# A change to a kernel

A Trainium2 kernel in Tile. Each change is traced through the code before it is run; then its result is given, and at the end why.

## The inputs

From the reference program:

~~~python
kernel_name = 'mk_gps_d2_gnn_r64_a6e6fc'
~~~

The reference program's inputs, by name, type and shape:

~~~text
x: float32 [1024, 512]
src: int32 [16384]
dst: int32 [16384]
edge_weight: float32 [16384]
L0_gnn_weight: float32 [512, 512]
L0_mix_ln1_g: float32 [2, 512]
L0_mix_ln1_b: float32 [2, 512]
L0_mix_ln2_g: float32 [2, 512]
L0_mix_ln2_b: float32 [2, 512]
L0_mix_Wq: float32 [2, 512, 512]
L0_mix_bq: float32 [2, 512]
L0_mix_Wk: float32 [2, 512, 512]
L0_mix_bk: float32 [2, 512]
L0_mix_Wv: float32 [2, 512, 512]
L0_mix_bv: float32 [2, 512]
L0_mix_Wo: float32 [2, 512, 512]
L0_mix_bo: float32 [2, 512]
L0_mix_proj: float32 [2, 256, 64]
L0_mix_W1: float32 [2, 512, 2048]
L0_mix_b1: float32 [2, 2048]
L0_mix_W2: float32 [2, 2048, 512]
L0_mix_b2: float32 [2, 512]
L0_ffn_wg: float32 [512, 8]
L0_ffn_bg: float32 [8]
L0_ffn_w1: float32 [8, 512, 1024]
L0_ffn_w3: float32 [8, 512, 1024]
L0_ffn_w2: float32 [8, 1024, 512]
L1_gnn_fc_w: float32 [512, 512]
L1_gnn_fc_b: float32 [512]
L1_gnn_w1_1: float32 [512, 512]
L1_gnn_w2_1: float32 [512, 512]
L1_gnn_b_1: float32 [512]
L1_gnn_w1_2: float32 [512, 512]
L1_gnn_w2_2: float32 [512, 512]
L1_gnn_b_2: float32 [512]
L1_mix_W_v: float32 [512, 512]
L1_mix_W_theta: float32 [512, 512]
L1_ffn_Wa: float32 [3, 160, 160]
L1_ffn_ba: float32 [3, 160]
L1_ffn_Ws: float32 [3, 160, 160]
L1_ffn_bs: float32 [3, 160]
~~~

## The kernel

This version passes the check below. Parts that the changes do not touch are left out, as marked.

~~~python
import itertools
import math
from contextlib import ExitStack
import concourse.bass as bass
import concourse.tile as tile
from concourse import mybir
from concourse._compat import with_exitstack
from concourse.masks import make_identity, make_lower_triangular, make_upper_triangular
F32 = mybir.dt.float32
BF = mybir.dt.bfloat16
F16 = mybir.dt.float16
I32 = mybir.dt.int32
AF = mybir.ActivationFunctionType
OP = mybir.AluOpType
AX = mybir.AxisListType
P = 128
N = 1024
D = 512
NT = N // P
KD = D // P
NE = 16384
NCHK = NE // P
NB = NT * NT
SCHK = (NE + NB * (P - 1)) // P
# ... lines 25 to 31 left out
MT = (2 * N + E * (P - 1)) // P
# ... lines 33 to 38 left out
def tile_kernel(
# ... lines 40 to 71 left out
    pb: bass.AP,
    pb2: bass.AP,
    out: bass.AP,
):
    nc = tc.nc
    const = ctx.enter_context(tc.tile_pool(name="const", bufs=1))
    small = ctx.enter_context(tc.tile_pool(name="small", bufs=2))
    wpool = ctx.enter_context(tc.tile_pool(name="w", bufs=6))
    main = ctx.enter_context(tc.tile_pool(name="main", bufs=1))
    psum = ctx.enter_context(tc.tile_pool(name="psum", bufs=8, space=bass.MemoryType.PSUM))
    dram = ctx.enter_context(tc.tile_pool(name="dram", bufs=1, space=bass.MemoryType.DRAM))
    RINGS = {"ps": 2, "pd": 2, "pe": 2, "pb": 2}
    def bank_of(ring):
        return psum.tile([P, 512], F32, name=ring, tag=ring, bufs=RINGS[ring])
    turn = itertools.cycle(("ps", "pd", "pe"))
    def bank():
        return bank_of(next(turn))
    def bank2():
        return bank_of("pb")
    def zipped(*streams):
        todo = []
        for k, st in enumerate(streams):
            total, at = sum(c for c, _ in st) or 1, 0
            for n, (c, f) in enumerate(st):
                todo.append(((at + c / 2) / total, k, n, f))
                at += c
        for _, _, _, f in sorted(todo, key=lambda e: e[:3]):
            f()
    def load_w(ap, queue=nc.sync):
        w = wpool.tile([P, KD, D], F32, name="w", tag="w")
        queue.dma_start(out=w, in_=ap.rearrange("(k p) o -> p k o", p=P))
        return w
    def row_bc(i):
        r = small.tile([P, D], F32, name="row", tag="row", bufs=3)
# ... lines 106 to 110 left out
    xc = main.tile([P, NT, D], F32, name="xc", tag="tok")
# ... lines 112 to 119 left out
    ones = const.tile([P, P], F32, name="ones")
    nc.vector.memset(ones, 1.0)
    root = small.tile([P, 1], F32, name="root", bufs=1)
    nc.scalar.activation(root, ones[:, 0:1], AF.Sqrt)
# ... lines 124 to 129 left out
    iota = srt.tile([P, 1, P], BF, name="iota")
    nc.gpsimd.iota(iota, pattern=[[0, 1], [1, P]], base=0, channel_multiplier=0,
                   allow_small_or_imprecise_dtypes=True)
    ones_bf = srt.tile([P, P], BF, name="ones_bf")
    nc.vector.memset(ones_bf, 1.0)
    tri_bf = srt.tile([P, P], BF, name="tri_bf")
    nc.vector.tensor_copy(tri_bf, tri)
    low_bf = srt.tile([P, P], BF, name="low_bf")
    make_lower_triangular(nc, low_bf, 1.0, diag=False)
    nc.vector.memset(low_bf[0:1, :], float(P))
    blk_i = srt.tile([1, 2 * P], I32, name="blk_i")
    scat_stack = ExitStack()
    scp = scat_stack.enter_context(tc.tile_pool(name="scat", bufs=1, side="right"))
    pos_e = scp.tile([P, NCHK], I32, name="pos_e")
    rec = scp.tile([P, NCHK, 4], F32, name="rec")
    row_stack, ln_stack = ExitStack(), ExitStack()
    yp = row_stack.enter_context(tc.tile_pool(name="rows", bufs=5, side="right"))
    lnp = ln_stack.enter_context(tc.tile_pool(name="turned", bufs=1))
# ... lines 148 to 154 left out
    def ln_scale(xt, tiles=range(NT), pinned=False):
# ... lines 156 to 164 left out
        nc.vector.tensor_scalar(sd[:, 0:n], mv[:, t0:t0 + n, 1], EPS, None, op0=OP.add)
# ... lines 166 to 169 left out
    def normalize(o, xt, mv, rs, t):
        nc.vector.tensor_scalar(o, xt[:, t, :], mv[:, t, 0:1], rs[:, t:t + 1],
                                op0=OP.subtract, op1=OP.mult)
    def transpose_half(dstT, tiles, half, gain=None, shift=None, ring=None):
        for k in range(KD):
            ps = bank() if ring is None else bank_of(ring[k % len(ring)])
            for j in range(4):
                nc.tensor.transpose(ps[:, j * P:(j + 1) * P], tiles[j][:, k * P:(k + 1) * P], ident)
            o = dstT[:, k, half * 512:(half + 1) * 512]
            if gain is None:
                nc.scalar.copy(o, ps)
            else:
                nc.scalar.activation(o, ps, AF.Identity, bias=shift[:, k:k + 1], scale=gain[:, k:k + 1])
    def turned_norm(c_gain, c_shift):
        yT = lnp.tile([P, KD, N], F32, name="yT", tag="yT")
        ys = {}
        def norm(tiles):
# ... lines 187 to 190 left out
        def turn(half):
            transpose_half(yT, [ys[half * 4 + j] for j in range(4)], half,
                           col[:, c_gain:c_gain + 4], col[:, c_shift:c_shift + 4])
        return yT, norm, turn
    def linear(ps, xT, w, t, start=True, stop=True):
        for k in range(KD):
            nc.tensor.matmul(ps, xT[:, k, t * P:(t + 1) * P], w[:, k, :],
                             start=start and k == 0, stop=stop and k == KD - 1)
    def linear_T(ps, xT, w, m, half):
        for k in range(KD):
            nc.tensor.matmul(ps, w[:, k, m * P:(m + 1) * P], xT[:, k, half * 512:(half + 1) * 512],
                             start=k == 0, stop=k == KD - 1)
    h_dram = dram.tile([N, D], F32, name="h_dram")
    xs_dram = dram.tile([MT * P, D], F32, name="xs_dram")
    rec_dram = dram.tile([P * SCHK, 4], F32, name="rec_dram")
    c_dram = dram.tile([N, N], F32, name="c_dram")
    ys_dram = dram.tile([MT * P, D], F32, name="ys_dram")
    h_rows = h_dram.rearrange("(t p) d -> p t d", p=P)
    wz = wpool.tile([P, KD, D], F32, name="wz", tag="w")
# ... lines 210 to 212 left out
    xnT = lnp.tile([P, KD, N], F32, name="xnT", tag="yT")
    def norm_T(t):
        mv, rs = ln_scale(xc, [t], pinned=True)
        normalize(xc[:, t, :], xc, mv, rs, t)
        ps = bank2()
# ... lines 218 to 221 left out
        nc.scalar.copy(xnT[:, :, t * P:(t + 1) * P], ps.rearrange("p (k n) -> p k n", k=KD))
    def features(t):
        ps = bank()
        linear(ps, xnT, gw, t)
        hs = yp.tile([P, D], F32, name="hrow", tag="y")
        nc.scalar.copy(hs, ps)
        nc.sync.dma_start(out=h_rows[:, t, :], in_=hs)
# ... lines 229 to 245 left out
    def sort_edges(sp):
        src_i = sp.tile([P, NCHK], I32, name="src_i")
        nc.scalar.dma_start(out=src_i, in_=src)
        dst_i = sp.tile([P, NCHK], I32, name="dst_i")
# ... lines 250 to 252 left out
        st = sp.tile([P, NCHK], I32, name="st_i")
        dt = sp.tile([P, NCHK], I32, name="dt_i")
        sl = sp.tile([P, NCHK], I32, name="sl_i")
# ... lines 256 to 261 left out
        bk = sp.tile([P, NCHK], BF, name="bk")
        nc.vector.scalar_tensor_tensor(bk, st, float(NT), dt, op0=OP.mult, op1=OP.add)
        yield
        ind = sp.tile([P, NB, NCHK], BF, name="ind")
        ps = bank2()
# ... lines 267 to 269 left out
        for b0 in range(0, NB, 8):
            for b in range(b0, b0 + 8):
                nc.vector.tensor_scalar(ind[:, b, :], bk, float(b), None, op0=OP.is_equal)
# ... lines 273 to 276 left out
        cc = sp.tile([P, NB], BF, name="cc")
        nc.vector.tensor_copy(cc, ps[:, 0:NB])
        yield
        ps = bank2()
        nc.tensor.matmul(ps[:, 0:NB], ones_bf, cc, start=True, stop=True)
        til = sp.tile([P, NB], F32, name="til_e")
        nc.vector.tensor_scalar(til, ps[:, 0:NB], 1.0 / P, (P - 1.0) / P - 0.5 + 0.5 / P,
                                op0=OP.mult, op1=OP.add)
        nc.vector.tensor_scalar(til, til, 8388608.0, None, op0=OP.add)
        nc.vector.tensor_scalar(til, til, -8388608.0, None, op0=OP.add)
# ... lines 287 to 316 left out
        nc.vector.scalar_tensor_tensor(pos_e, dt, float(SCHK), st, op0=OP.mult, op1=OP.add)
# ... lines 318 to 324 left out
        nc.vector.tensor_reduce(bid, past, AX.X, OP.add)
        yield
        ps = bank2()
# ... lines 328 to 330 left out
    def scatter_edges(cs):
        for c in cs:
# ... lines 333 to 335 left out
    def build_blocks(bp, AC):
# ... lines 337 to 339 left out
        wb = bp.tile([P, SCHK], BF, name="w_b", bufs=1)
# ... lines 341 to 345 left out
        def one_hots(g):
            os = bp.tile([P, GRP, P], BF, name="os", bufs=3)
            od = bp.tile([P, GRP, P], BF, name="od", bufs=3)
# ... lines 349 to 353 left out
        def weighted(g, os):
            ow = bp.tile([P, GRP, 3, P], BF, name="ow", bufs=2)
            for j in range(GRP):
                for b in range(3):
                    nc.scalar.activation(ow[:, j, b, :], os[:, j, :], AF.Copy, scale=w3[:, b, g + j:g + j + 1])
            return ow
        def blocks(g, os, od, ow):
            _, at = nc.values_load_multi_w_load_instructions(
                blk_i[0:1, g:g + GRP], engines=[mybir.EngineType.DVE], min_val=0, max_val=NB - 1,
# ... lines 363 to 387 left out
    for i in range(2):
        with tc.tile_pool(name="attn", bufs=2) as ap:
            wk, wq, wv, wo = w_first if i == 0 else [load_w(a[i]) for a in (Wk, Wq, Wv, Wo)]
            yT, _, turn_y = following
            oT = ap.tile([P, KD, N], F32, name="oT", bufs=1)
            va = ap.tile([P, NT, D], F32, name="va", bufs=1)
            bv, bo = rows_first if i == 0 else [row_bc(r + i) for r in (R_BV, R_BO)]
            kept = [{} for _ in range(HEADS // 2)]
            def values(t):
                ps = bank()
                linear(ps, yT, wv, t)
                nc.vector.tensor_add(va[:, t, :], ps, bv)
            def project(pr, key):
                w, cb = (wk, C_BK) if key else (wq, C_BQ)
                a = ap.tile([P, N], F32, name="kT" if key else "qT", bufs=1 if key else 2)
                def half_(half):
                    ps = bank_of("ps")
                    linear_T(ps, yT, w, pr, half)
                    nc.scalar.activation(a[:, half * 512:(half + 1) * 512], ps, AF.Identity,
                                         bias=col[:, cb + 4 * i + pr:cb + 4 * i + pr + 1])
                def squares():
                    sq = ap.tile([P, N], F32, name="sq", bufs=1)
                    nc.scalar.activation(sq, a, AF.Square)
                    kept[pr]["sq"] = sq
                def norms():
                    sq = kept[pr]["sq"]
                    ps = bank_of("ps")
                    for q in range(2):
                        nc.tensor.matmul(ps[32 * q:32 * q + 32, :], blk, sq[:, q * 512:(q + 1) * 512],
                                         start=True, stop=True)
                    nc.scalar.copy(sq[0:64, 0:512], ps[0:64, :])
                def turned():
                    sq = kept[pr]["sq"]
                    pt = bank_of("pb")
                    for j in range(4):
                        nc.tensor.transpose(pt[:, 64 * j:64 * j + 64], sq[0:64, j * P:(j + 1) * P],
# ... lines 424 to 429 left out
                return ([(3.5, lambda: half_(0)), (3.5, lambda: half_(1))], [(0.1, squares)],
                        [(0.9, norms), (0.4, turned)])
            def dots(a, t, ring):
                pss = [bank_of(ring) for _ in range(2)]
                for b in range(2):
                    for h in range(2):
                        r = slice(h * DH, (h + 1) * DH)
# ... lines 437 to 440 left out
            def key_features(pr):
                kds = [ap.tile([P, NT, NBF + 1], F32, name="kd", bufs=3) for _ in range(2)]
# ... lines 443 to 446 left out
                def some(t):
                    for h, ps in enumerate(dots(kept[pr]["kT"], t, "pd")):
                        nc.scalar.copy(kds[h][:, t:t + 2, 0:NBF], ps.rearrange("p (t m) -> p t m", t=2))
                        nc.vector.tensor_reduce(km[:, h, t // 2:t // 2 + 1], ps, AX.X, OP.max)
                def across():
                    k1 = ap.tile([P, 2], F32, name="k1")
                    nc.vector.tensor_reduce(k1, km, AX.X, OP.max)
                    pt = bank_of("pb")
                    nc.tensor.transpose(pt[0:2, 0:P], k1, ident)
                    k2 = ap.tile([2, 1], F32, name="k2")
                    nc.vector.tensor_reduce(k2, pt[0:2, 0:P], AX.X, OP.max)
                    k3 = ap.tile([2, 2], F32, name="k3")
                    nc.vector.tensor_scalar(k3, ident[0:2, 0:2], k2, -NRM, op0=OP.mult, op1=OP.mult)
                    kept[pr]["k3"] = k3
                def finish():
                    pt = bank_of("pb")
                    nc.tensor.matmul(pt[:, 0:2], ones[0:2, :], kept[pr]["k3"], start=True, stop=True)
                    ka = ap.tile([P, 2], F32, name="ka")
                    nc.vector.tensor_copy(ka, pt[:, 0:2])
                    kbs = [ap.tile([P, NT], F32, name="kb") for _ in range(2)]
                    for h in range(2):
                        nc.vector.tensor_scalar(kbs[h], kept[pr]["kn"][:, :, h], -1.0, ka[:, h:h + 1],
                                                op0=OP.mult, op1=OP.add)
                    kept[pr]["kb"] = kbs
                    kept[pr]["ks"] = ap.tile([P, 2, NBF], F32, name="ksum", bufs=1)
                def exps(h, t0):
                    kd, kb = kds[h], kept[pr]["kb"][h]
                    for t in range(t0, t0 + 4):
                        nc.scalar.activation(kd[:, t, 0:NBF], kd[:, t, 0:NBF], AF.Exp,
                                             bias=kb[:, t:t + 1], scale=NRM)
                def total(h):
# ... lines 478 to 482 left out
                    nc.vector.scalar_tensor_tensor(kept[pr]["ks"][:, h], s2[:, 0], NT * KEPS, s2[:, 1],
                                                   op0=OP.add, op1=OP.add)
                def spread():
                    ps = bank_of("ps")
                    nc.tensor.matmul(ps, ones, kept[pr]["ks"].rearrange("p h m -> p (h m)"),
                                     start=True, stop=True)
                    sb = ap.tile([P, 2, NBF], F32, name="ksb")
                    nc.scalar.copy(sb.rearrange("p h m -> p (h m)"), ps)
# ... lines 491 to 494 left out
            def contexts(pr):
                def gather():
                    ps = bank_of("ps")
# ... lines 498 to 503 left out
                    nc.vector.tensor_scalar(sv, ps[:, NBF:NBF + 1], KEPS, None, op0=OP.mult)
                    ct = ap.tile([P, NBF], F32, name="cxT", bufs=1)
                    nc.vector.tensor_scalar(ct, ps[:, 0:NBF], sv, None, op0=OP.add)
                    kept[pr]["cxT"] = ct
                def turn():
                    ct = kept[pr]["cxT"]
                    pt = bank_of("pb")
# ... lines 511 to 516 left out
            def query_features(pr, half):
                qp = ap.tile([P, 4, 512], F32, name="qp")
                kept[pr]["qp", half] = qp
                held = {}
                def first(j):
                    t = half * 4 + j
                    qes = []
                    for h, ps in enumerate(dots(kept[pr]["qT"], t, "pe")):
                        qm = ap.tile([P, 2], F32, name="qm", bufs=4)
                        nc.vector.tensor_reduce(qm, ps.rearrange("p (b m) -> p b m", b=2), AX.X, OP.max)
                        qb = ap.tile([P, 2], F32, name="qb", bufs=4)
                        nc.vector.scalar_tensor_tensor(qb, qm, -NRM, kept[pr]["qn"][:, t:t + 2, h],
                                                       op0=OP.mult, op1=OP.subtract)
                        qe = yp.tile([P, 2, NBF], F32, name="qe", tag="y")
                        for b in range(2):
                            nc.scalar.activation(qe[:, b, :], ps[:, b * NBF:(b + 1) * NBF], AF.Exp,
                                                 bias=qb[:, b:b + 1], scale=NRM)
                        qes.append(qe)
                    held[j] = qes
                def between_(j):
                    for h in range(2):
                        qe = held[j][h]
                        qd = ap.tile([P, 2], F32, name="qd", bufs=4)
                        for b in range(2):
                            junk = ap.tile([P, NBF], F32, name="junk", bufs=1)
                            nc.vector.scalar_tensor_tensor(junk, qe[:, b, :], KEPS, kept[pr]["ksb"][:, h],
                                                           op0=OP.add, op1=OP.mult,
                                                           accum_out=qd[:, b:b + 1])
                        rd = ap.tile([P, 2], F32, name="rd", bufs=4)
                        nc.vector.reciprocal(rd, qd)
                        for b in range(2):
                            nc.vector.tensor_scalar(qe[:, b, :], qe[:, b, :], KEPS, rd[:, b:b + 1],
                                                    op0=OP.add, op1=OP.mult)
                def second(j, h):
                    pt = bank_of("pb")
# ... lines 552 to 556 left out
                    nc.scalar.copy(qp[:, 2 * h:2 * h + 2, j * P:(j + 2) * P],
# ... lines 558 to 561 left out
            def draws(pr, half):
                def some():
                    qp, cx = kept[pr]["qp", half], kept[pr]["cx"]
                    po = bank_of("ps")
                    for m in range(2):
                        for h in range(2):
                            nc.tensor.matmul(po[h * DH:(h + 1) * DH, :], cx[:, m, h * DH:(h + 1) * DH],
                                             qp[:, 2 * h + m, :], start=m == 0, stop=m == 1)
                    nc.scalar.copy(oT[:, pr, half * 512:(half + 1) * 512], po)
                return [(2.0, some)]
            def out_part(t, prs, ring=None):
                ps = bank_of(ring) if ring else bank()
# ... lines 574 to 616 left out
        with tc.tile_pool(name="ffn", bufs=2) as fp, ExitStack() as ctx_e:
# ... lines 618 to 636 left out
            def between():
# ... lines 638 to 641 left out
                for _ in range(min(2, len(clear))):
                    part = clear.pop(0)
                    tc.keep_in_program_order(nc.scalar.activation(
                        part, ones[:, 0:1].to_broadcast([P, NB // 8 * 2 * P]), AF.Copy, scale=0.0))
# ... lines 646 to 649 left out
            for f in range(FF // 512):
                w1 = load_w(W1[i][:, f * 512:(f + 1) * 512])
                w2 = load_w(W2[i][f * 512:(f + 1) * 512, :])
                if i == 1 and f == FF // 512 - 2:
                    for t in range(NT):
                        xr = small.tile([P, D], F32, name="row", tag="row", bufs=3)
                        nc.sync.dma_start(out=xr, in_=x_t[:, t, :])
                        nc.gpsimd.tensor_add(xc[:, t, :], xc[:, t, :], xr)
                if i == 1 and f == FF // 512 - 1:
                    hw = [wpool.tile([P, KD, D], F32, name="hw", tag="w") for _ in range(2)]
                    for a in range(2):
                        nc.sync.dma_start(out=hw[a], in_=h_rows[:, 4 * a:4 * a + 4, :])
                hT = fp.tile([P, 4, N], F32, name="hT")
                for half in range(2):
                    if f == 0 and half == 1:
                        turn_y(1)
                        edges_beside(hT)
                    for m in range(4):
                        c = C_B1 + 16 * i + 4 * f + m
                        ps = bank()
                        linear_T(ps, yT, w1, m, half)
                        nc.scalar.activation(hT[:, m, half * 512:(half + 1) * 512], ps, AF.Gelu,
                                             bias=col[:, c:c + 1])
                        if f or half:
# ... lines 674 to 676 left out
                for t in range(NT):
                    ps = bank()
                    linear(ps, hT, w2, t)
# ... lines 680 to 685 left out
            for _ in build:
                pass
    ln_stack.close()
    keep = ctx.enter_context(tc.tile_pool(name="keep", bufs=1))
    norm = keep.tile([P, NT], F32, name="norm")
    X = xc
    ALPHA = 0.1
    def graph_w(w, layer, c, pinned=False):
        beta = math.log(1.0 / (layer + 1) + 1.0)
        wf = w.rearrange("p k o -> p (k o)")
        ins = nc.vector.tensor_scalar(wf, wf, c * beta, None, op0=OP.mult)
        if pinned:
            tc.keep_in_program_order(ins)
        for k in range(KD):
            b = w[:, k, k * P:(k + 1) * P]
            nc.vector.scalar_tensor_tensor(b, ident, c * (1.0 - beta), b, op0=OP.mult, op1=OP.add)
# ... lines 702 to 704 left out
    def product_steps(fcw, w):
        for m in range(KD + 1):
            ps = bank_of("pd")
# ... lines 708 to 713 left out
            nc.scalar.copy(Fz[:, m, :] if m < KD else rz, ps)
            yield
    with tc.tile_pool(name="route", bufs=1) as mp:
# ... lines 717 to 743 left out
        def turn_tile(t):
# ... lines 745 to 748 left out
            nc.scalar.copy(xTs[t].rearrange("p k n -> p (k n)"), pt)
# ... lines 750 to 754 left out
        def norms():
            ps = bank()
            for u in range(NT):
                nc.tensor.matmul(ps[:, u:u + 1], sums[:, u, :], ones[:, 0:1], start=True, stop=True)
            nc.vector.tensor_scalar(norm, ps[:, 0:NT], 1.0, None, op0=OP.max)
            nc.scalar.activation(norm, norm, AF.Sqrt)
            nc.vector.reciprocal(norm, norm)
        def expert(pool, at):
            ws = []
            for src_w, rows, cs in ((ew1, slice(0, D), slice(0, 512)), (ew3, slice(0, D), slice(0, 512)),
                                    (ew1, slice(0, D), slice(512, FE)), (ew3, slice(0, D), slice(512, FE)),
                                    (ew2, slice(0, 512), slice(0, D)), (ew2, slice(512, FE), slice(0, D))):
                w = pool.tile([P, KD, D], F32, name="w", tag="w")
                nc.sync.dma_start(out=w, in_=src_w[at, rows, cs].rearrange("e (k p) o -> p (e k) o", p=P))
                ws.append(w)
# ... lines 770 to 777 left out
        def filled(n):
            for _ in range(n):
                next(fill, None)
        with edge_stack:
            sums = ep.tile([P, NT, P], F32, name="sums")
            for t in range(NT):
# ... lines 784 to 786 left out
                nc.sync.dma_start(out=c_dram[t * P:(t + 1) * P, :].rearrange("p (u d) -> p u d", d=P),
                                  in_=AC[:, NT * t:NT * (t + 1), 0:P])
                ps = bank()
# ... lines 790 to 793 left out
                mv, rs = ln_scale(X, [t])
                normalize(yn[:, t, :], X, mv, rs, t)
# ... lines 796 to 806 left out
            nc.scalar.activation(t1("warm")[:, 0, :], ones[:, 0:1], AF.Exp)
            logits(NT - 1)
            filled(FILL[2])
        first = expert(wpool, slice(0, 1))
        lm = t1("lm")
        nc.vector.tensor_reduce(lm, lg, AX.X, OP.max)
# ... lines 813 to 815 left out
        nc.vector.tensor_reduce(ls, lg, AX.X, OP.add)
# ... lines 817 to 819 left out
        def pick(ss, tag):
            mx = t1("mx" + tag)
            nc.vector.tensor_reduce(mx, ss, AX.X, OP.max)
# ... lines 823 to 826 left out
            nc.vector.tensor_reduce(first, oh, AX.X, OP.min)
# ... lines 828 to 831 left out
        nc.vector.scalar_tensor_tensor(sc2, oh1, -4.0, sc, op0=OP.mult, op1=OP.add)
# ... lines 833 to 836 left out
        pst = bank()
        nc.tensor.matmul(pst[:, 0:NT * E], ones, sf, start=True, stop=True)
        psr = bank()
# ... lines 840 to 845 left out
        nc.vector.tensor_reduce(til[:, 0, :], tot.rearrange("p t e -> p e t"), AX.X, OP.add)
        nc.vector.tensor_scalar(til, til, 1.0 / P, (P - 1.0) / P - 0.5 + 0.5 / P, op0=OP.mult, op1=OP.add)
        nc.vector.tensor_scalar(til, til, 8388608.0, None, op0=OP.add)
        nc.vector.tensor_scalar(til, til, -8388608.0, 1.0, op0=OP.add, op1=OP.max)
# ... lines 850 to 852 left out
        nc.vector.tensor_reduce(end[:, 0:E], pre, AX.X, OP.add)
        beg = mp.tile([P, 1, E], F32, name="beg")
        nc.vector.tensor_scalar(beg[:, 0, :], end[:, 0:E], float(P), None, op0=OP.mult)
        row = t8("row")
        nc.vector.tensor_add(row, psr[:, 0:NT * E].rearrange("p (t e) -> p t e", e=E),
                             beg.to_broadcast([P, NT, E]))
        nc.vector.tensor_add(row, row, cum)
        pos = keep.tile([P, 2, NT], I32, name="pos")
        afs = []
        for k, oh in enumerate((oh1, oh2)):
            at = t8("at")
            nc.vector.tensor_mul(at, oh, row)
            afs.append(t1("af" + str(k)))
            nc.vector.tensor_reduce(afs[k], at, AX.X, OP.add)
            nc.vector.tensor_copy(pos[:, k, :], afs[k][:, :, 0])
        filled(FILL[3])
        px = bank()
        for t in range(NT):
            oh = mp.tile([P, P], F32, name="oh_x", bufs=NT)
            nc.vector.tensor_scalar(oh, iof, afs[0][:, t, :], None, op0=OP.is_equal)
            nc.vector.scalar_tensor_tensor(oh, iof, afs[1][:, t, :], oh, op0=OP.is_equal, op1=OP.add)
            nc.tensor.matmul(px, oh, yn[:, t, :], start=t == 0, stop=t == NT - 1)
        scat = []
        for t in range(NT):
            for k in range(2):
# ... lines 878 to 883 left out
                scat.append(ins.ins)
# ... lines 885 to 889 left out
        nc.vector.tensor_reduce(te, past, AX.X, OP.add)
        te_i = keep.tile([P, MT], I32, name="te_i")
        nc.vector.tensor_copy(te_i, te)
        nt_i = keep.tile([1, 1], I32, name="nt_i")
        nc.vector.tensor_copy(nt_i, end[0:1, E:E + 1])
        def weight(ss, mx, tag, other=None):
# ... lines 896 to 903 left out
            nc.vector.tensor_scalar(near, near, -1.0, 1.0, op0=OP.mult, op1=OP.add)
# ... lines 905 to 911 left out
            nc.vector.tensor_reduce(m, ex, AX.X, OP.add)
# ... lines 913 to 915 left out
        no1 = t8("no1")
        nc.vector.tensor_scalar(no1, oh1, -1.0, 1.0, op0=OP.mult, op1=OP.add)
        m2 = weight(sc2, mx2, "b", no1)
        filled(KD * (KD + 1))
        edge_rest.close()
        with tc.tile_pool(name="moe", bufs=2) as mp, tc.tile_pool(name="mw", bufs=6) as mw:
            def weights(j):
                e = nc.sync.value_load(te_i[0:1, j:j + 1], min_val=0, max_val=E - 1)
                return expert(wpool if j % 2 == 0 and j < MT_ALWAYS else mw, bass.ds(e, 1))
            def turned_rows(j):
                xs = mp.tile([P, D], F32, name="xs", bufs=3)
                if j == 0:
                    nc.vector.tensor_copy(xs, px)
                else:
                    nc.gpsimd.dma_start(out=xs, in_=xs_dram[j * P:(j + 1) * P, :])
                pt = bank2()
                for k in range(KD):
                    nc.tensor.transpose(pt[:, k * P:(k + 1) * P], xs[:, k * P:(k + 1) * P], ident)
                xT = mp.tile([P, KD, P], F32, name="xT")
                nc.vector.tensor_copy(xT.rearrange("p k n -> p (k n)"), pt)
                return xT
            def hidden(xT, ws, between):
                h = mp.tile([P, FE], F32, name="h")
                for f in range(2):
                    if f == 1:
                        between()
                    pa = bank()
                    for k in range(KD):
                        nc.tensor.matmul(pa, xT[:, k, :], ws[2 * f][:, k, :], start=k == 0, stop=k == KD - 1)
                    pg = bank()
                    for k in range(KD):
                        nc.tensor.matmul(pg, xT[:, k, :], ws[2 * f + 1][:, k, :], start=k == 0, stop=k == KD - 1)
                    ga = mp.tile([P, 512], F32, name="ga")
                    nc.scalar.activation(ga, pa, AF.Gelu)
                    nc.vector.tensor_mul(h[:, f * 512:(f + 1) * 512], pg, ga)
                return h
            def outputs(j, ws, h):
                hT = mp.tile([P, 8, P], F32, name="hT")
                for f in range(2):
                    pt = bank2()
                    for k in range(4):
                        nc.tensor.transpose(pt[:, k * P:(k + 1) * P], h[:, f * 512 + k * P:f * 512 + (k + 1) * P],
                                            ident)
                    o = hT[:, 4 * f:4 * f + 4, :].rearrange("p k n -> p (k n)")
                    if f == 0:
                        nc.scalar.copy(o, pt)
                    else:
                        nc.vector.tensor_copy(o, pt)
                ps = bank()
                for k in range(8):
                    nc.tensor.matmul(ps, hT[:, k, :], ws[4 + k // 4][:, k % 4, :], start=k == 0, stop=k == 7)
                yo = mp.tile([P, D], F32, name="yo")
                nc.scalar.copy(yo, ps)
                nc.gpsimd.dma_start(out=ys_dram[j * P:(j + 1) * P, :], in_=yo)
            def work(tiles, late=None):
                prev, xTs = None, {tiles[0]: turned_rows(tiles[0])}
                def turn_next(j):
                    if 0 < j < tiles[-1]:
                        xTs[j + 1] = turned_rows(j + 1)
                for j in tiles:
                    ws = first if j == 0 else weights(j)
                    if j == 1:
                        outputs(*prev)
                        xTs[1] = turned_rows(1)
                    h = hidden(xTs.pop(j), ws, lambda j=j: turn_next(j))
                    if j > 1 and prev is not None:
                        outputs(*prev)
                    prev = (j, ws, h)
                if late is not None:
                    late()
                outputs(*prev)
            gws = []
            def load_graph():
                gws.extend(load_w(a) for a in (fc_w, w2_1, w2_2))
            work(range(MT_ALWAYS), load_graph)
            fcw = gws[0]
            wb1 = graph_w(gws[1], 0, ALPHA)
            wb2 = graph_w(gws[2], 1, ALPHA)
            rows_g = [row_bc(R_GB1), row_bc(R_GB2)]
            used = nc.values_load(nt_i[0:1, 0:1], min_val=2 * N // P, max_val=MT)
# ... lines 996 to 1003 stand in the diff
                for k in range(KD):
                    nc.tensor.matmul(pss[m], fcw[:, k, m * P:(m + 1) * P], w[:, k, :],
                                     start=k == 0, stop=k == KD - 1)
            pr = bank_of("pb")
            for k in range(KD):
                nc.tensor.matmul(pr, col[:, C_FCB + k:C_FCB + k + 1].to_broadcast([P, P]), w[:, k, :],
                                 start=k == 0, stop=k == KD - 1)
            o = wpool.tile([P, KD, D], F32, name="wf", tag="w")
            for m in range(KD):
                nc.scalar.copy(o[:, m, :], pss[m])
            r = keep.tile([P, D], F32, name="rf", tag="rf", bufs=2)
            nc.scalar.copy(r, pr)
            return o, r
# ... lines 1017 to 1022 stand in the diff
                tiles = range(half * 4, half * 4 + 4)
                gs = []
                for t in tiles:
                    for k, m in ((0, m1), (1, m2)):
                        g = cp.tile([P, D], F32, name="g")
                        nc.gpsimd.indirect_dma_start(
                            out=g, out_offset=None, in_=ys_dram[:, :],
                            in_offset=bass.IndirectOffsetOnAxis(ap=pos[:, k, t:t + 1], axis=0))
                        gs.append((t, m, g))
                for t, m, g in gs:
                    nc.vector.scalar_tensor_tensor(X[:, t, :], g, m[:, t, 0:1], X[:, t, :],
                                                   op0=OP.mult, op1=OP.add)
                mv, rs = ln_scale(X, tiles)
                for t in tiles:
                    normalize(y[:, t, :], X, mv, rs, t)
            nc.gpsimd.tensor_add(r1, r1, rows_g[0])
        F2, r2 = through_fc(wb2)
        nc.gpsimd.tensor_add(r2, r2, rows_g[1])
        wth = load_w(W_thT)
        wv = load_w(W_vT)
        wa2 = graph_w(load_w(w1_2), 1, 1.0 - ALPHA)
        pg = [bank_of(r) for r in ("pd", "pe", "pd", "pe")]
        for half in range(2):
            tiles = range(half * 4, half * 4 + 4)
            transpose_half(xnT, [y[:, t, :] for t in tiles], half, ring=("ps", "pb"))
            for t in tiles:
                for m in range(KD):
                    nc.tensor.matmul(pg[m][:, m * P:D], y[:, t, m * P:(m + 1) * P], y[:, t, m * P:D],
                                     start=t == 0, stop=t == NT - 1)
        def square(name):
            return lp.tile([P, KD, D], F32, name=name, tag="sq", bufs=2)
        G = square("G")
        for m in range(KD):
            nc.scalar.copy(G[:, m, m * P:D], pg[m][:, m * P:D])
        def mirror(ms):
            for m in ms:
                pt = bank2()
                for k in range(m):
                    nc.tensor.transpose(pt[:, k * P:(k + 1) * P], G[:, k, m * P:(m + 1) * P], ident)
# ... lines 1062 to 1076 stand in the diff
                    nc.tensor.matmul(ps, a[:, k, m * P:(m + 1) * P], b[:, k, :], start=k == 0, stop=k == KD - 1)
                nc.scalar.activation(o[:, m, :], ps, AF.Copy, scale=scale)
            return o
        z(0)
        mirror((1, 2))
        z(1)
# ... lines 1083 to 1092 stand in the diff
                             start=k == 0, stop=k == KD - 1)
        vm = lp.tile([P, D], F32, name="yt", bufs=3)
# ... lines 1095 to 1130 stand in the diff
            nc.vector.scalar_tensor_tensor(X[:, t, :], yt, 0.0, X[:, t, :], op0=OP.max, op1=OP.add)
        H = NT // 2
        up = ctx2.enter_context(tc.tile_pool(name="alu", bufs=1))
        wt0 = up.tile([36, 320], F32, name="wt0")
        for g in range(2):
            nc.sync.dma_start(out=wt0[32 * g:32 * g + 4, :], in_=p0T)
        wt1 = up.tile([P, 2, GE], F32, name="wt1")
        nc.sync.dma_start(out=wt1, in_=p1T)
        wt1c = up.tile([64, GE], F32, name="wt1c")
        nc.sync.dma_start(out=wt1c, in_=p1cT)
        wt2 = up.tile([P, 3, 32], F32, name="wt2")
        nc.gpsimd.memset(wt2, 0.0)
        nc.sync.dma_start(out=wt2[:, :, 0:4], in_=p2T)
        bt = up.tile([P, 6], F32, name="bt")
        nc.sync.dma_start(out=bt, in_=pb)
        bt2 = up.tile([P, 1, 4], F32, name="bt2")
        nc.sync.dma_start(out=bt2[:, 0, :], in_=bass.AP(tensor=pb2.tensor, offset=pb2.offset,
                                                          ap=[[0, P], [1, 4]]))
        down = up.tile([P, 4, 16], F32, name="down")
        nc.gpsimd.iota(down, pattern=[[0, 4], [-1, 16]], base=16, channel_multiplier=0,
                       allow_small_or_imprecise_dtypes=True)
        downb = down.rearrange("p g i -> p (g i)")[:, None, :].to_broadcast([P, H, 64])
        i16 = up.tile([P, 1, 1, 16], F32, name="i16")
        nc.gpsimd.iota(i16, pattern=[[0, 1], [0, 1], [1, 16]], base=0, channel_multiplier=0,
                       allow_small_or_imprecise_dtypes=True)
        feat = up.tile([P, H, 36], F32, name="feat")
        nc.gpsimd.memset(feat, 0.0)
        xn = lp.tile([P, NT, P], F32, name="xn", tag="tok", bufs=2)
        up1, dn1 = (up.tile([P, NT], F32, name=n) for n in ("up1", "dn1"))
        hid = ctp.tile([P, 2, 2, 3, 512], F32, name="hid", tag="CT")
        out_t = out.rearrange("(t p) d -> p t d", p=P)
        def adder(half):
            tiles = range(half * H, half * H + H)
            x4, n4 = X[:, half * H:half * H + H, :], xn[:, half * H:half * H + H, :]
            k = {}
            def norms(ts=tiles):
                mv, rs = ln_scale(X, ts)
                for t in ts:
                    nc.vector.tensor_scalar(xn[:, t, :], X[:, t, 0:P], mv[:, t, 0:1], rs[:, t:t + 1],
                                            op0=OP.subtract, op1=OP.mult)
                r = slice(ts[0], ts[0] + len(ts))
                nc.vector.scalar_tensor_tensor(dn1[:, r], mv[:, r, 0], -1.0, rs[:, r], op0=OP.mult, op1=OP.mult)
                nc.vector.tensor_scalar(up1[:, r], rs[:, r], 1.0, None, op0=OP.add)
                for t in ts:
                    nc.scalar.activation(X[:, t, :], X[:, t, :], AF.Identity, bias=dn1[:, t:t + 1],
                                         scale=up1[:, t:t + 1])
            def features():
                gt = up.tile([P, H, 64], F32, name="gt")
                nc.vector.scalar_tensor_tensor(gt, n4[:, :, 16:80], 0.5, downb, op0=OP.is_gt, op1=OP.mult)
                mx = up.tile([P, H, 4], F32, name="mxn")
                nc.vector.tensor_reduce(mx, gt.rearrange("p t (g i) -> p t g i", g=4), AX.X, OP.max)
                nib = up.tile([P, H, 4], F32, name="nib")
                nc.vector.tensor_scalar(nib, mx, -1.0, 16.0, op0=OP.mult, op1=OP.add)
                for pos in range(2):
                    f = feat[:, :, 32 * pos:32 * pos + 4]
                    nc.vector.scalar_tensor_tensor(f[:, :, 0:2], mx[:, :, pos::2], 0.0, nib[:, :, pos::2],
                                                   op0=OP.is_gt, op1=OP.mult)
                    nc.vector.tensor_copy(f[:, :, 2:4], n4[:, :, 105:107])
                ps = bank()
                for j in range(H):
                    nc.tensor.transpose(ps[0:36, j * P:(j + 1) * P], feat[:, j, :], ident)
                gT = up.tile([36, 512], F32, name="gT")
                nc.vector.tensor_copy(gT, ps[0:36, :])
                k["gT"] = gT
            def choices():
                fl = up.tile([P, H, 3], F32, name="fl")
                nc.vector.tensor_scalar(fl, n4[:, :, 0:3], 0.5, None, op0=OP.is_gt)
                sel = up.tile([P, H, 1, 2], F32, name="sel")
                nc.vector.tensor_mul(sel[:, :, 0, 0], fl[:, :, 0], fl[:, :, 1])
                nc.vector.tensor_sub(sel[:, :, 0, 1], fl[:, :, 0], sel[:, :, 0, 0])
                nc.vector.tensor_mul(sel[:, :, 0, 1], sel[:, :, 0, 1], fl[:, :, 2])
                act = up.tile([P, H, 1, 1], F32, name="act")
                nc.vector.tensor_add(act[:, :, 0, 0], sel[:, :, 0, 0], sel[:, :, 0, 1])
                k["sel"], k["act"] = sel, act
                for c in (slice(0, P), slice(2 * P, D)):
                    nc.sync.dma_start(out=out_t[:, half * H:half * H + H, c], in_=x4[:, :, c])
            def relu(o, ps, m, c, eng):
                b = bt[0:m, c:c + 1]
                if eng:
                    nc.scalar.activation(o[0:m], ps[0:m], AF.Relu, bias=b)
                else:
                    nc.vector.tensor_scalar(o[0:m], ps[0:m], b, 0.0, op0=OP.add, op1=OP.max)
            def first(c):
                m = 64 if c == 2 else P
                pss = [bank() for _ in range(2)]
                for pos in range(2):
                    r = slice(32 * pos, 32 * pos + 4)
# ... lines 1218 to 1221 left out
            def second(pos):
                h = hid[:, 0, pos]
                pa, pbk, pc = bank(), bank(), bank()
# ... lines 1225 to 1231 left out
                for q in range(2):
                    r = slice(32 * q, 32 * q + 32)
                    nc.tensor.matmul(pc[r], wt1c[r, P:GE], h[r, 2, :], start=False, stop=True)
                for c, ps in enumerate((pa, pbk, pc)):
                    relu(hid[:, 1, pos, c, :], ps, 64 if c == 2 else P, 3 + c, (c + pos) % 2)
            def third():
                ps = bank()
# ... lines 1239 to 1243 left out
                nc.scalar.copy(yT, ps[0:64, :])
                k["yT"] = yT
            def turned():
                ps = bank()
# ... lines 1248 to 1256 left out
            def last():
# ... lines 1258 to 1265 left out
                nc.vector.tensor_scalar(res, res, 8388608.0, None, op0=OP.add)
                nc.vector.tensor_scalar(res, res, -8388608.0, None, op0=OP.add)
# ... lines 1268 to 1271 left out
                nc.vector.scalar_tensor_tensor(ohf, ohf, 2.0, act[:, :, 0, :].to_broadcast([P, H, 32]),
                                               op0=OP.mult, op1=OP.mult)
                cy = up.tile([P, H, 1], F32, name="cy")
                nc.vector.scalar_tensor_tensor(cy, ys[:, :, 1, 1:2], 0.5, act[:, :, 0, :],
                                               op0=OP.is_gt, op1=OP.mult)
# ... lines 1277 to 1280 left out
                nc.sync.dma_start(out=out_t[:, half * H:half * H + H, P:2 * P], in_=x4[:, :, P:2 * P])
# ... lines 1282 to 1287 left out
        def node_and_norm(t):
            node(t)
            norms1([t])
        for t in range(H):
            node(t)
        norms0()
        zipped([(6.9, lambda t=t: node_and_norm(t)) for t in range(H, NT)], [(4.0, lambda: None)] + steps0)
        for _, f in rest0[:2] + steps1[:1] + rest0[2:] + steps1[1:] + rest1:
            f()
def kernel(**inputs):
# ... lines 1298 to 1312 left out
    arrays = {
# ... lines 1314 to 1338 left out
        "pb": np.stack([a for l in range(2)
# ... lines 1340 to 1345 left out
    for name, a in arrays.items():
        a = np.ascontiguousarray(a)
        sent[f"in_{name}"] = a
        args.append(nc.dram_tensor(f"in_{name}", a.shape, mybir.dt.from_np(a.dtype), kind="ExternalInput").ap())
    args.append(nc.dram_tensor("out_0", (N, D), F32, kind="ExternalOutput").ap())
# ... lines 1351 to 1354 left out
~~~

## The check

Each version is built for the chip and then run in the instruction-level simulator with its race detector on. The run must end, and the outputs must be finite and agree with the reference within bounds. A version can fail by a data race, a semaphore race, a deadlock, NaN or inf, wrong values, a read of memory that it has not written, or a refusal by the build. The simulator fills memory that was never written with NaN and refuses most reads of bytes that still belong to an earlier tile. Tile gives a tile its slot at its first write; tiles of one tag take their slots in the order in which the code first writes them, while other ready work may be reordered; a deadlock over slots is found when the kernel is built.

## Change 1, to the kernel above

~~~diff
--- before.py
+++ after.py
@@ -996,8 +996,7 @@
             with tc.If(used > MT_ALWAYS):
                 work(range(MT_ALWAYS, MT))
     with tc.tile_pool(name="ct", bufs=1) as ctp, ExitStack() as ctx2:
-        CT = ctp.tile([P, NT, N], F32, name="CT", tag="CT")
-        nc.sync.dma_start(out=CT, in_=c_dram.rearrange("(t p) d -> p t d", p=P))
+        CT = ctp.tile([P, 2, NT, N], BF, name="CT", tag="CT")
         def through_fc(w):
             pss = [bank() for _ in range(KD)]
             for m in range(KD):
@@ -1017,6 +1016,23 @@
         lp = ctx2.enter_context(tc.tile_pool(name="l1", bufs=1))
         xnT = lp.tile([P, KD, N], F32, name="xnT")
         y = lp.tile([P, NT, D], F32, name="y", tag="tok", bufs=2)
+        over = lp.tile([P, 2 * NT], F32, name="over")
+        def counts(t):
+            for h in range(2):
+                c = slice(h * 512, (h + 1) * 512)
+                raw = lp.tile([P, D], F32, name="yt", bufs=3)
+                nc.sync.dma_start(out=raw, in_=c_dram[t * P:(t + 1) * P, c])
+                big = lp.tile([P, D], F32, name="yt", bufs=3)
+                nc.vector.tensor_scalar(big, raw, 2147483648.0, None, op0=OP.add)
+                nc.vector.tensor_scalar(CT[:, 1, t, c], big, -2147483648.0, None, op0=OP.add)
+                nc.vector.scalar_tensor_tensor(CT[:, 0, t, c], CT[:, 1, t, c], -1.0, raw,
+                                               op0=OP.mult, op1=OP.add,
+                                               accum_out=over[:, 2 * t + h:2 * t + h + 1])
+        def parts(o, row):
+            for b in range(3):
+                nc.scalar.copy(o[b], row)
+                if b < 2:
+                    nc.vector.tensor_sub(row, row, o[b])
         F1, r1 = through_fc(wb1)
         with tc.tile_pool(name="comb", bufs=8) as cp:
             for half in range(2):
@@ -1062,15 +1078,21 @@
                 nc.scalar.copy(G[:, m, 0:m * P], pt[:, 0:m * P])
         xs_ = lp.tile([P, KD], F32, name="xs_")
         nc.vector.tensor_reduce(xs_, xnT, AX.X, OP.add)
-        zs = lp.tile([P, NT, D], F32, name="zs", tag="tok", bufs=2)
+        for t in range(NT):
+            counts(t)
+        ov = lp.tile([P, 1], F32, name="ov")
+        nc.vector.tensor_reduce(ov, over, AX.X, OP.add)
+        zs = lp.tile([P, 2, NT, D], BF, name="zs", tag="tok", bufs=2)
+        zs2 = wpool.tile([P, NT, D], BF, name="zs2", tag="w")
+        zp = [zs[:, 0], zs[:, 1], zs2]
         def z(t):
             ps = bank()
             linear(ps, xnT, Fz, t)
             yt = lp.tile([P, D], F32, name="yt", bufs=3)
             nc.vector.tensor_add(yt, ps, rz)
-            nc.vector.tensor_scalar(zs[:, t, :], yt, norm[:, t:t + 1], None, op0=OP.mult)
-        def squares(a, b, scale):
-            o = square("sq")
+            nc.vector.tensor_scalar(yt, yt, norm[:, t:t + 1], None, op0=OP.mult)
+            parts([zb[:, t, :] for zb in zp], yt)
+        def squares(a, b, scale, o):
             for m in range(KD):
                 ps = bank()
                 for k in range(KD):
@@ -1083,10 +1105,14 @@
         mirror((3,))
         for t in range(2, 4):
             z(t)
-        T1 = squares(G, wth, 1.0)
+        po = bank_of("pb")
+        nc.tensor.matmul(po[:, 0:1], ones, ov, start=True, stop=True)
+        ov_i = lp.tile([1, 1], I32, name="ov_i")
+        nc.vector.tensor_scalar(ov_i, po[0:1, 0:1], -1.0, float(NE), op0=OP.mult, op1=OP.add)
+        T1 = squares(G, wth, 1.0, square("sq"))
         for t in range(4, NT):
             z(t)
-        kv = squares(T1, wv, 1.0 / (N * math.sqrt(D)))
+        kv = squares(T1, wv, 1.0 / (N * math.sqrt(D)), wpool.tile([P, KD, D], F32, name="kv", tag="w"))
         ps = bank()
         for k in range(KD):
             nc.tensor.matmul(ps, xs_[:, k:k + 1].to_broadcast([P, P]), wv[:, k, :],
@@ -1095,36 +1121,50 @@
         nc.vector.tensor_scalar(vm, ps, 1.0 / N, None, op0=OP.mult)
         for t in range(NT):
             nc.gpsimd.tensor_add(X[:, t, :], X[:, t, :], vm)
-        hs = lp.tile([P, NT, D], F32, name="hs", tag="tok", bufs=2)
-        for u in range(NT):
-            ps = bank()
+        hs = lp.tile([P, 2, NT, D], BF, name="hs", tag="tok", bufs=2)
+        hs2 = wpool.tile([P, NT, D], BF, name="hs2", tag="w")
+        hp = [hs[:, 0], hs[:, 1], hs2]
+        fTs = [square("fT") for _ in range(2)]
+        def convolutions(cs):
+            cps = [(CT[:, c], b) for c in cs for b in range(3)]
+            for u in range(NT):
+                ps = bank()
+                for t in range(NT):
+                    for n, (c, b) in enumerate(cps):
+                        nc.tensor.matmul(ps, c[:, t, u * P:(u + 1) * P], zp[b][:, t, :],
+                                         start=t == 0 and n == 0,
+                                         stop=t == NT - 1 and n == len(cps) - 1)
+                ps2 = bank()
+                linear(ps2, xnT, F1, u)
+                yt = lp.tile([P, D], F32, name="yt", bufs=3)
+                nc.vector.tensor_add(yt, ps2, r1)
+                nc.vector.scalar_tensor_tensor(yt, ps, norm[:, u:u + 1], yt, op0=OP.mult, op1=OP.add)
+                nc.vector.tensor_scalar(yt, yt, 0.0, norm[:, u:u + 1], op0=OP.max, op1=OP.mult)
+                parts([hb[:, u, :] for hb in hp], yt)
             for t in range(NT):
-                nc.tensor.matmul(ps, CT[:, t, u * P:(u + 1) * P], zs[:, t, :], start=t == 0, stop=t == NT - 1)
+                ps = bank()
+                linear(ps, xnT, kv, t)
+                nc.vector.tensor_add(X[:, t, :], ps, X[:, t, :])
+            for half in range(2):
+                for m in range(KD):
+                    ps = bank()
+                    for k in range(NT):
+                        for n, (c, b) in enumerate(cps):
+                            nc.tensor.matmul(ps, hp[b][:, k, m * P:(m + 1) * P],
+                                             c[:, k, half * 512:(half + 1) * 512],
+                                             start=k == 0 and n == 0,
+                                             stop=k == NT - 1 and n == len(cps) - 1)
+                    nc.scalar.copy(fTs[half][:, m, :], ps)
+        many = nc.values_load(ov_i[0:1, 0:1], min_val=0, max_val=NE)
+        with tc.If(many < 1) as few:
+            convolutions((0,))
+        with few.Else():
+            convolutions((0, 1))
+        def node(t):
             ps2 = bank()
-            linear(ps2, xnT, F1, u)
-            yt = lp.tile([P, D], F32, name="yt", bufs=3)
-            nc.vector.tensor_add(yt, ps2, r1)
-            nc.vector.scalar_tensor_tensor(yt, ps, norm[:, u:u + 1], yt, op0=OP.mult, op1=OP.add)
-            nc.vector.tensor_scalar(hs[:, u, :], yt, 0.0, norm[:, u:u + 1], op0=OP.max, op1=OP.mult)
-        for t in range(NT):
-            ps = bank()
-            linear(ps, xnT, kv, t)
-            nc.vector.tensor_add(X[:, t, :], ps, X[:, t, :])
-        fTs = []
-        for half in range(2):
-            fT = square("fT")
-            fTs.append(fT)
-            for m in range(KD):
-                ps = bank()
-                for k in range(NT):
-                    nc.tensor.matmul(ps, hs[:, k, m * P:(m + 1) * P], CT[:, k, half * 512:(half + 1) * 512],
-                                     start=k == 0, stop=k == NT - 1)
-                nc.scalar.copy(fT[:, m, :], ps)
-        def node(t):
+            linear(ps2, xnT, F2, t)
             ps = bank()
             linear(ps, fTs[t // 4], wa2, t % 4)
-            ps2 = bank()
-            linear(ps2, xnT, F2, t)
             yt = lp.tile([P, D], F32, name="yt", bufs=3)
             nc.vector.tensor_add(yt, ps2, r2)
             nc.vector.scalar_tensor_tensor(yt, ps, norm[:, t:t + 1], yt, op0=OP.mult, op1=OP.add)
~~~

### Trace

1. The diff, hunk by hunk.
- `CT` becomes `[P, 2, NT, N]` BF, and its single load from `c_dram` goes.
- New `over`, `counts(t)` (tag `yt`, writes `CT` and `over`) and `parts` (three-way bf16 split).
- `counts` is called for 8 tiles; new `ov`; `zs` becomes `[P, 2, NT, D]` BF, with `zs2` in `wpool` tag `w`; `z` ends in `parts`.
- A `pb` bank sums `ov` into `ov_i` (I32); `squares` takes its output tile; `kv` moves from tag `sq` to tag `w`.
- `hs`, `hs2` and `fTs` are declared outside, and `convolutions` runs in an `If` and an `Else` chosen by `ov_i`; `node` swaps its two linears.

2. Sizes. `CT` was 8·1024·4 = 32768 B and is 2·8·1024·2 = 32768 B. `zs` and `hs` were 8·512·4 = 16384 B and are 2·8·512·2 = 16384 B. `zs2` and `hs2` are 8·512·2 = 8192 B, the size of a `w` slot (4·512·4). `over`, `ov` and `ov_i` take 64 B and two small paddings. `hid` under tag `CT` is 24576 B. Growth is small; no sum is made here.

3. Do the split values stay exact? `big = raw + 2147483648.0`: at 2^31 the fp32 step is 256, so a count c becomes 2^31 plus the nearest multiple of 256. Subtracting leaves 0, 256, ..., at most 16384 = 64·256, within bf16's eight significant bits. `CT[:, 0] = -CT[:, 1] + raw` lies in [-128, 128], also exact. For c = 3: high 0, low 3. For c = 128: the tie goes to the even multiple, high 0, low 128. For c = 200: high 256, low -56. The rounding to nearest is the one used by `til` with 8388608.0. It closes for integer counts; the lines filling `AC[..., 0:P]` are left out, though `AC` is copied to `c_dram` and the name and use say edge counts.

4. Is every byte of `CT` and `over` written? t = 0 writes `CT[:, 0:2, 0, 0:512]`, column 0, then the other half, column 1; t = 4 gives columns 8 and 9; t = 7 gives 14 and 15. All 16 columns of `over` are written before `tensor_reduce(ov, over, ...)`. `raw` comes from `c_dram[t * P:(t + 1) * P, c]`, written in the `edge_stack` block under the same tile, and Tile tracks that dependency. Covered.

5. Operands of the new Vector instructions. All inputs of `counts` are SBUF and start at partition 0. The accumulator goes to F32 `over`, not to the bf16 output. `junk`/`qd` use the same instruction with an accumulator, there with op1 mult; the wanted meaning here is the sum of the output. With op1 = add, a reduction by op1 is also a sum, so both readings agree. Whether the builder objects to a bf16 main output beside an F32 accumulator is not shown; the accumulation itself is not low precision.

6. The selector. With no count above 128, the low parts total NE, so `ov_i = -16384 + 16384 = 0` and `many < 1` takes `convolutions((0,))`. With a count above 128, the low total falls by the sum of highs, `ov_i` is at least 256, and both planes are used. `po[0:1, 0:1]` is the column total, since `ones` is `[P, P]` of 1.0 and `ov` has 128 partitions. Could `ov_i` exceed `max_val=NE`? Only if counts round up, such as 81 cells of 200 (81·256 = 20736). The drawn inputs are 16384 edges over about a million cells; the drawing lines are not printed, but such concentration would need a deliberate construction.

7. Precision of `parts`. Trip b = 0: `o[0] = bf16(row)`, `row -= o[0]`; b = 1: the same on the remainder; b = 2: the last copy with no subtraction. Three eight-bit parts cover fp32's 24 bits to about its rounding. Each product with an exact bf16 count accumulates in FP32 PSUM. In the first branch, `cps` has 3 entries and each bank gets 8·3 = 24 matmuls: `start` at t = 0, n = 0 only, `stop` at t = 7, n = 2; the Else has 48. One group per bank, as the Trainium skill's PSUM page asks of the first matmul. Both operands are bf16 in each matmul. Values agree.

8. Tag `w`, six slots. After the second `through_fc`, `fcw`, `wb1` and `wb2` have no reader left. Live then: F1, F2, `wth`, `wv`, `wa2` (five). `zs2` first written in `z(0)` is the sixth. `kv` is first written after `T1`, whose matmuls are the last readers of `wth`: seventh tile, freed slot. `hs2` is first written in the branch, after `kv` and `vm` finish with `wv`. Live: F1, F2, `wa2`, `zs2`, `kv`, `hs2`, exactly six. Could `Fz` also hold a `w` slot, making seven at `z(0)`? Its allocation is among the left-out lines and cannot be read; `product_steps` fills `Fz` while `expert(wpool, ...)` fills six `w` tiles, which speaks against it without proving it.

9. Tags `sq` and `tok`, two slots each. `sq`: G, T1, then `fT` twice. G's last reader is `T1`'s matmuls and T1's is `kv`'s, both before the branch. `tok`: `y`, `zs`, `hs`, `xn`; `y` is last read by the transposes and `pg` matmuls, so `hs` has a slot; `xn` follows the branch, when `zs` is done. No release needed inside the branch lies after it.

10. Tag `yt`, three slots. `counts` writes raw, big, raw, big; each is released by its own iteration's Vector ops. Then `z`, `vm` and the convolution rows follow in code order. In place: `tensor_sub(row, row, o[b])` waits for `scalar.copy(o[b], row)` through both `row` and `o[b]`. Tile orders these. No cycle appears.

11. The branch. `hs`, `hs2` and both `fTs` are written in full on either path before they are read: `hp` by u = 0..7, `fTs[half]` by m = 0..3. `X += kv` occurs once on the path taken. `with few.Else()` directly follows the If. A tile whose slot is given in the If is written again in the Else; `hs` is still live, so this is the same slot. How waits are balanced over an untaken path is the builder's work and is not visible.

12. PSUM. `po` shares `pb` with `mirror`, whose banks are read out. Each `bank()` ring holds two, and `convolutions` keeps at most two banks open per row. The swap in `node` only moves rings: `ps2` and `ps` are both read by the same Vector lines. `hid` under tag `CT` waits for the branch's readers of `CT`. Closed.

13. Weighing. Splitting, coverage, start flags and slots all close. The riskiest new access is the first write of `hs2` in the branch with all six `w` slots in play; `T1` freeing `wth` and `kv`/`vm` freeing `wv` close it. Residual doubts are `Fz`'s pool, the accumulator form and the two-branch tile writes. The forecast is a pass.

Verdict before the run: it passes the check (chance of passing: 77 in 100).

### Result

The version passed the check.

## Why change 1 passed

A near version deadlocked:

~~~text
DeadlockException: Deadlock detected!
Tile fT_11350 (needed by I-11855, InstTensorCopy from kernel.py::1156) is waiting for a slot of tag 'sq' of pool 'l1' (bufs=2); all of that tag's slots are held by fT_11349, sq_11307.
If the tiles on a line above must be live at the same time, raise bufs= for their tag or give some of them another tag.
  line 1390, in kernel: with tile.TileContext(nc) as tc:
~~~

From that version to this one:

~~~diff
--- before.py
+++ after.py
@@ -1023,6 +1023,8 @@
                 raw = lp.tile([P, D], F32, name="yt", bufs=3)
                 nc.sync.dma_start(out=raw, in_=c_dram[t * P:(t + 1) * P, c])
-                nc.vector.tensor_scalar(CT[:, 0, t, c], raw, 256.0, None, op0=OP.mod)
-                nc.vector.scalar_tensor_tensor(CT[:, 1, t, c], CT[:, 0, t, c], -1.0, raw,
+                big = lp.tile([P, D], F32, name="yt", bufs=3)
+                nc.vector.tensor_scalar(big, raw, 2147483648.0, None, op0=OP.add)
+                nc.vector.tensor_scalar(CT[:, 1, t, c], big, -2147483648.0, None, op0=OP.add)
+                nc.vector.scalar_tensor_tensor(CT[:, 0, t, c], CT[:, 1, t, c], -1.0, raw,
                                                op0=OP.mult, op1=OP.add,
                                                accum_out=over[:, 2 * t + h:2 * t + h + 1])
@@ -1091,6 +1093,5 @@
             nc.vector.tensor_scalar(yt, yt, norm[:, t:t + 1], None, op0=OP.mult)
             parts([zb[:, t, :] for zb in zp], yt)
-        def squares(a, b, scale):
-            o = square("sq")
+        def squares(a, b, scale, o):
             for m in range(KD):
                 ps = bank()
@@ -1108,9 +1109,9 @@
         nc.tensor.matmul(po[:, 0:1], ones, ov, start=True, stop=True)
         ov_i = lp.tile([1, 1], I32, name="ov_i")
-        nc.vector.tensor_copy(ov_i, po[0:1, 0:1])
-        T1 = squares(G, wth, 1.0)
+        nc.vector.tensor_scalar(ov_i, po[0:1, 0:1], -1.0, float(NE), op0=OP.mult, op1=OP.add)
+        T1 = squares(G, wth, 1.0, square("sq"))
         for t in range(4, NT):
             z(t)
-        kv = squares(T1, wv, 1.0 / (N * math.sqrt(D)))
+        kv = squares(T1, wv, 1.0 / (N * math.sqrt(D)), wpool.tile([P, KD, D], F32, name="kv", tag="w"))
         ps = bank()
         for k in range(KD):
~~~

The tight place is tag `sq`, with two slots. `fTs = [square("fT") for _ in range(2)]` are both filled inside the branch and read by `node` after it, so they need both slots there. `convolutions` also reads `kv` in `linear(ps, xnT, kv, t)`, and its body is issued twice, under the `If` and the `Else`.

In the near version `squares` made its own `square("sq")`, so `kv` held a slot when the second `fT` was first written by `nc.scalar.copy(fTs[half][:, m, :], ps)`, which the hunk headers place at line 1156 of that version. `sq_11307` is `kv`: only T1 and `kv` bear the name `sq`, and T1 is read out before the branch. The message lists `fT_11349` and `sq_11307` as the holders. `kv` is written before the branch and read inside it, so it keeps its slot until the `If` and its `Else` end, past the `If` copy's first write of `fT_11350`: a cycle.

The rule, from the message and the code's order: tiles live together may not outnumber a tag's slots. Here `squares(a, b, scale, o)` gives `kv` a tile of tag `w`. G and T1 are read out before the branch. Tag `w` then holds F1, F2, `wa2`, `zs2`, `kv` and `hs2`: six of six.

The kernel before the change had no branch there: its only `kv` reads preceded both `fT` tiles.

On a chip. No chip run of this version is shown, and a pass in the simulator leaves that open.

The trace in hindsight. The forecast was right. Steps 8 and 9 decided it: step 8 counted six `w` tiles in the branch with `kv` among them, and step 9 found both `sq` slots free for the two `fT` tiles. Neither said why `kv` could not stay in `sq`: it is written before the branch and read inside it, so it keeps its slot until the branch ends. The sizes, the `over` columns, the 24 and 48 matmuls and the 81·256 = 20736 case recount correctly. Step 8 on `Fz` and step 3 on `AC` rested on left-out lines; step 11 left the branch to the builder. The pass settles the slots, the accumulator form and the two-branch writes for the check. It took whichever branch its inputs chose; the other is not run.

To carry over. When straight-line code becomes a body issued under both an `If` and its `Else`, count a tile written before the branch and read in that body as live until the `If` and its `Else` end, and recount the tag's slots against tiles first written inside.
